# A change to a kernel

A Trainium2 kernel in raw Bass. Each change is traced through the code before it is run; then its result is given, and at the end why.

## The inputs

From the reference program:

~~~python
kernel_name = 'mk_macaron_d1_jaxref_r8_f661d2'
_drawn_inputs = setup_inputs
def setup_inputs(seed: int=0):
    np.random.seed(seed)
    _w = jnp.asarray
    def _L0_attn_setup():
        import jax, jax.numpy as jnp
        import numpy as np
        W_SEG = 256
        R = 4
        H = 16
        key = jax.random.key(seed)
        k0, k1, k2 = jax.random.split(key, 3)
        B, S, Hid = (2, 1024, 128)
        X = jax.random.normal(k0, (B, S, Hid), dtype=jnp.float32)
        Wq = jax.random.normal(k1, (Hid, Hid), dtype=jnp.float32) * 0.02
        bq = jnp.zeros((Hid,), jnp.float32)
        Wkv = jax.random.normal(k2, (Hid, 2 * Hid), dtype=jnp.float32) * 0.02
        bkv = jnp.zeros((2 * Hid,), jnp.float32)
        return {'X': X, 'Wq': Wq, 'bq': bq, 'Wkv': Wkv, 'bkv': bkv}
    _L0_attn_in = _L0_attn_setup()
    def _L0_ffn_setup():
        import jax, jax.numpy as jnp
        import numpy as np
        B, S, D, H, E = (4, 256, 128, 512, 8)
        key = jax.random.key(seed)
        ks = jax.random.split(key, 8)
        s_d = 1.0 / np.sqrt(D)
        s_h = 1.0 / np.sqrt(H)
        return {'x': jax.random.normal(ks[0], (B, S, D), dtype=jnp.float32), 'gate_w': jax.random.uniform(ks[1], (E, D), jnp.float32, -s_d, s_d), 'gate_b': jax.random.uniform(ks[2], (E,), jnp.float32, -s_d, s_d), 'w1': jax.random.uniform(ks[3], (E, H, D), jnp.float32, -s_d, s_d), 'b1': jax.random.uniform(ks[4], (E, H), jnp.float32, -s_d, s_d), 'w2': jax.random.uniform(ks[5], (E, D, H), jnp.float32, -s_h, s_h), 'b2': jax.random.uniform(ks[6], (E, D), jnp.float32, -s_h, s_h)}
    _L0_ffn_in = _L0_ffn_setup()
    _d = {'L0_attn_X': _L0_attn_in['X'], 'L0_attn_Wq': _L0_attn_in['Wq'], 'L0_attn_bq': _L0_attn_in['bq'], 'L0_attn_Wkv': _L0_attn_in['Wkv'], 'L0_attn_bkv': _L0_attn_in['bkv'], 'L0_ffn_gate_w': _L0_ffn_in['gate_w'], 'L0_ffn_gate_b': _L0_ffn_in['gate_b'], 'L0_ffn_w1': _L0_ffn_in['w1'], 'L0_ffn_b1': _L0_ffn_in['b1'], 'L0_ffn_w2': _L0_ffn_in['w2'], 'L0_ffn_b2': _L0_ffn_in['b2']}
    _x0 = _d['L0_attn_X']
    _d['L0_attn_X'] = jax.random.normal(jax.random.fold_in(jax.random.key(seed), 1), (32, 256, 128), dtype=_x0.dtype)
    del _x0
    return _d
def setup_inputs(seed=0):
    import zlib
    import numpy as np
    out = dict(_drawn_inputs(seed))
    spreads = {'L0_attn_bq': (0.0, 0.8), 'L0_attn_bkv': (0.0, 0.1)}
    factors = {'L0_attn_Wq': 8.0, 'L0_attn_Wkv': 2.919}
    for name, (base, spread) in spreads.items():
        noise = np.random.default_rng([zlib.crc32(name.encode()), seed]).standard_normal(out[name].shape)
        drawn = base * np.exp(spread * noise) if base else spread * noise
        out[name] = jnp.asarray(drawn.astype(out[name].dtype))
    for name, factor in factors.items():
        out[name] = (out[name] * factor).astype(out[name].dtype)
    return out
~~~

## The kernel

This version passes the check below. Parts that the changes do not touch are left out, as marked.

~~~python
from contextlib import ExitStack
import numpy as np
import concourse.bass as bass
from concourse import mybir
ALU = mybir.AluOpType
ACT = mybir.ActivationFunctionType
AX = mybir.AxisListType
ENGINE = mybir.EngineType
F32 = mybir.dt.float32
BF16 = mybir.dt.bfloat16
I32 = mybir.dt.int32
U32 = mybir.dt.uint32
P = 128
HEADS, HEAD_DIM, R = 16, 8, 4
CLASS_HEADS = HEADS // R
CLASS_CH = CLASS_HEADS * HEAD_DIM
ROWS = CLASS_HEADS // 2
PAIR = 2 * (HEAD_DIM + 1)
TOKENS_MAX = 8192
REGION = TOKENS_MAX // P + 1
SLOTS_MAX = 40
C_IDENT, C_TRI, C_IOTA, C_LOWER, C_HEAD, C_SLOT, C_REGION, C_EXPERT, C_END = (
# ... lines 23 to 36 left out
def macaron_kernel(nc, x, w_qkv, b_qkv, gate_w, gate_b, w1, b1, w2, b2, consts, out):
    TOKENS, D = x.shape
    E = gate_w.shape[1]
    HID = w1.shape[2]
    HC = HID // P
    CHUNKS = TOKENS // (P * R)
    TILES = TOKENS // P
# ... lines 44 to 47 left out
    LAST = 3
    QUAD, QUADS = 4, 10
    RING = QUAD * QUADS
    WORK = TILES + E - 1
    SLOTS = -(-WORK // QUAD) * QUAD
# ... lines 53 to 61 left out
    def table_slots(k):
        return -(-spans[k][1] // QUAD) * QUAD - spans[k][0]
    W = D + 8
    C_MEAN, C_RSTD, C_TOKEN = D, D + 1, D + 7
    STATS = 6
    OUT_W = D + STATS
    NOBODY = 1 << 20
    PACK = HID + HC + D
    WEIGHT_SLOTS = 6
    HC_ACT = 3
    SEQ = P // 2
    EPS = 1e-5
    SCALE = float(1.0 / np.sqrt(HEAD_DIM))
    QKV = 3 * CLASS_CH
    TG_MAX = max(chunks for _, chunks in groups.values()) * R
    sorted_rows = nc.dram_tensor("sorted_rows", ((1 + E * REGION) * P, W), F32, kind="Internal").ap()
    sorted_tiles = sorted_rows.rearrange("(n p) w -> n p w", p=P)
    x1 = nc.dram_tensor("x1", (TOKENS, OUT_W), F32, kind="Internal").ap()
# ... lines 80 to 85 left out
    TN_MAX = max(norms.values()) * R
    STEPS = range(-3, CHUNKS + 2)
# ... lines 88 to 91 left out
    def stream_bank(n):
        return n % 2 if stream[n][0] == "ffn0" else 0
# ... lines 94 to 104 left out
    RANK_TILE = 14
    def number(f, i):
        return f * WORK + i
    def ring(f, i):
        return (f * SLOTS + i) % RING
    def quad_of(f, i):
        return (f * SLOTS + i) // QUAD % QUADS
    def quad_count(f, i):
        q = (f * SLOTS + i) // QUAD
        return sum(min(QUAD, WORK - (m * QUAD) % SLOTS) for m in range(q % QUADS, q + 1, QUADS))
    def ring_before(f, i):
        s = f * SLOTS + i + QUAD - 1 - RING
        if s < 0:
            return None
        return (s // SLOTS, min(s % SLOTS, WORK - 1))
    with ExitStack() as ctx:
        def sb(name, shape, dt=F32):
            return ctx.enter_context(nc.sbuf_tensor(name, shape, dt))
        def sem(name):
            return ctx.enter_context(nc.semaphore(name))
        bank = [ctx.enter_context(nc.psum_tensor(f"bank{i}", [P, 512], F32)) for i in range(8)]
        cst = sb("cst", [P, C_END])
        ident = cst[:, C_IDENT:C_IDENT + P]
# ... lines 128 to 138 left out
        w2_sb = sb("w2_sb", [P, E, HC, D])
# ... lines 140 to 174 left out
        before = sb("before", [P, E + 1])
# ... lines 176 to 183 left out
        tile_of = [sb(f"tile_of{f}", [P, SLOTS], I32) for f in range(2)]
        expert_of = [sb(f"expert_of{f}", [P, SLOTS], I32) for f in range(2)]
        pad_row = [sb(f"pad_row{f}", [P, E], I32) for f in range(2)]
        tile_rows = sb("tile_rows", [P, RING, W])
        tile_no = tile_rows[:].bitcast(U32)[:, :, C_TOKEN:C_TOKEN + 1]
        y_rows = sb("y_rows", [P, RING, OUT_W])
        stage_w = sb("stage_w", [P, WEIGHT_SLOTS, PACK])
        x_stage = sb("x_stage", [P, 2, D])
        xT = sb("xT", [P, 2, P])
        hT = sb("hT", [P, 2, HC, P])
        residual = sb("residual", [P, 2, D])
        V_SLOTS = 3
        qkv = sb("qkv", [P, R, QKV])
        qk = sb("qk", [P, 2, R, CLASS_CH])
        q_by_class = sb("q_by_class", [P, R, P])
        k_by_head = sb("k_by_head", [P, CLASS_HEADS, P])
        v_pairs = sb("v_pairs", [P, V_SLOTS, R, ROWS, 2, PAIR])
# ... lines 201 to 207 left out
        pack_loaded, w2_loaded = sem("pack_loaded"), sem("w2_loaded")
# ... lines 209 to 214 left out
        var_ready, std_ready, rstd_ready = sem("var_ready"), sem("std_ready"), sem("rstd_ready")
        xc_done, xc_copied = sem("xc_done"), sem("xc_copied")
        logits_done, logits_taken = sem("logits_done"), sem("logits_taken")
        onehot_ready, ranks_done = sem("onehot_ready"), sem("ranks_done")
        routed, tabled = sem("routed"), sem("tabled")
        landed = [sem(f"landed{s}") for s in range(2)]
        pads_stored = sem("pads_stored")
        rows_loaded = [sem(f"rows_loaded{q}") for q in range(QUADS)]
        w_staged = [sem(f"w_staged{w}") for w in range(WEIGHT_SLOTS)]
        x_staged, xT_done, xT_copied = sem("x_staged"), sem("xT_done"), sem("xT_copied")
        h_a_done, h_v_done, relu_a, relu_v = sem("h_a_done"), sem("h_v_done"), sem("relu_a"), sem("relu_v")
        y_done, residual_ready, y_ready = sem("y_done"), sem("residual_ready"), sem("y_ready")
        y_summed = sem("y_summed")
        qkv_done, qkv_scaled, qk_ready, v_ready = sem("qkv_done"), sem("qkv_scaled"), sem("qk_ready"), sem("v_ready")
        qkT_done, q_ready, k_ready = sem("qkT_done"), sem("q_ready"), sem("k_ready")
        scores_done, shifted, exp_done = sem("scores_done"), sem("shifted"), sem("exp_done")
        probsT_done, probsT_copied = sem("probsT_done"), sem("probsT_copied")
        ctx_done, ctx_used, x2_ready = sem("ctx_done"), sem("ctx_used"), sem("x2_ready")
        block = ctx.enter_context(nc.Block())
        def logits_bank(k):
            return 2 + k[1] % 2 if k[0] == 0 else 3
        def ranks_of(k):
            n = (groups[k][1] * R + 1) * E
            if k[0] == 0:
                return bank[6 + k[1] % 2][:, 0:n]
            if k[1] == LAST:
                return bank[7][:, 0:n]
            at = groups[k][1] * R * E
            return bank[3][:, at:at + n]
        def wait_landed(eng, q):
            for m in (q - 1, q):
                if m >= 0:
                    eng.wait_ge(landed[m % 2], 16 * (m // 2 + 1))
        def load4(eng, which, table, i, top):
            _, values = nc.values_load_multi_w_load_instructions(
                table[0:1, i:i + QUAD], engines=(which,), min_val=0, max_val=top,
                skip_runtime_bounds_check_because="list_tiles makes them, within the tables for any routing")
            return values
        @block.sync
        def _(sp):
            for c in range(CHUNKS):
                sp.dma_start(x_sb[:, c * R:(c + 1) * R, 0:D], x_chunks[:, c]).then_inc(x_loaded[c], 16)
            sp.dma_start(w_pack[:, :, 0:HID], w1).then_inc(pack_loaded, 16)
            sp.dma_start(w_pack[:, :, HID:HID + HC], b1.rearrange("p (e c) -> p e c", c=HC)).then_inc(pack_loaded, 16)
            sp.dma_start(w_pack[:, :, HID + HC:PACK], b2.partition_broadcast(P)).then_inc(pack_loaded, 16)
            sp.dma_start(w2_sb[:], w2).then_inc(w2_loaded, 16)
            sp.wait_ge(fillers_made, 2)
            sp.dma_start(sorted_tiles[0], filler[:]).then_inc(fillers_stored, 16)
            sp.wait_ge(fillers_stored, 16)
            sp.wait_ge(pack_loaded, 48)
            def load_rows(f, i, n):
                before_these = ring_before(f, i)
                if before_these:
                    wait_landed(sp, pool_no["out", *before_these])
                at = load4(sp, ENGINE.SP, tile_of[f], i, E * REGION)
                for j in range(n):
                    s = ring(f, i + j)
                    sp.dma_start(tile_rows[:, s:s + 1, :],
                                 sorted_tiles[bass.ds(at[j], 1)].rearrange("n p w -> p n w")
                                 ).then_inc(rows_loaded[quad_of(f, i)], 16)
            def stage_weights(f, i, n):
                expert = load4(sp, ENGINE.SP, expert_of[f], i, E - 1)
                for j in range(n):
                    m = number(f, i + j)
                    if m >= WEIGHT_SLOTS:
                        freed = m - WEIGHT_SLOTS + 1
                        sp.wait_ge(h_v_done, freed)
                        sp.wait_ge(relu_a, freed)
                        sp.wait_ge(relu_v, freed)
                        sp.wait_ge(residual_ready, freed)
                    w = m % WEIGHT_SLOTS
                    sp.dma_start(stage_w[:, w:w + 1, :],
                                 w_pack[:, bass.ds(expert[j], 1), :]).then_inc(w_staged[w], 16)
            def store_pads(f):
                sp.wait_ge(tabled, list_no[f, LAST] + 1)
                for i in range(0, E, QUAD):
                    at = load4(sp, ENGINE.SP, pad_row[f], i, (1 + (E - 1) * REGION) * P + TOKENS)
                    for j in range(QUAD):
                        sp.dma_start(sorted_rows[bass.ds(at[j], P), :], filler[:]).then_inc(pads_stored, 16)
            for f in range(2):
                for g in range(1, LAST + 1):
                    lo, hi = spans[f, g]
                    quads = [(i, min(QUAD, hi - i)) for i in range(lo, hi, QUAD)]
                    sp.wait_ge(tabled, list_no[f, g] + 1)
                    stage_weights(f, *quads[0])
                    wait_landed(sp, pool_no["rows", (f, g), groups[f, g][1] * R - 1])
                    if g == LAST:
                        sp.wait_ge(pads_stored, 16 * E * (f + 1))
                    load_rows(f, *quads[0])
                    for q in range(1, len(quads) + 1):
                        if q < len(quads):
                            load_rows(f, *quads[q])
                        if q >= 2:
                            stage_weights(f, *quads[q - 1])
                        if g == LAST - 1 and q == len(quads):
                            store_pads(f)
                if f == 0:
                    wait_landed(sp, pool_no["out", 0, WORK - 1])
                    for c in range(CHUNKS):
                        sp.dma_start(x_sb[:, c * R:(c + 1) * R, 0:OUT_W], x1_chunks[:, c]).then_inc(x_loaded[c], 16)
            wait_landed(sp, pool_no["out", 1, WORK - 1])
        @block.gpsimd
        def _(pool):
# ... lines 318 to 325 left out
            nc.gpsimd.memset(v_pairs[:], 0.0).then_inc(blocks_cleared, 1)
            pool.wait_ge(blocks_cleared, 2)
            for h in range(2):
                s = slice(h * SEQ, (h + 1) * SEQ)
                at = h * (HEAD_DIM + 1) + HEAD_DIM
                for slot in range(V_SLOTS):
                    columns = v_pairs[s, slot, :, :, :, at:at + 1].rearrange("p r w b o -> p r (w b o)")
                    nc.gpsimd.memset(columns, 1.0).then_inc(blocks_cleared, 1)
            pool.wait_ge(blocks_cleared, 2 + 2 * V_SLOTS)
            pool.wait_ge(numbered, 2)
            for q, item in enumerate(pool_order):
                if item[0] == "rows":
                    _, k, t = item
                    if t == 0:
                        pool.wait_ge(routed, phase_no[k] + 1)
                    if q >= 2:
                        pool.wait_ge(landed[q % 2], 16 * (q // 2))
                    pool.indirect_dma_start(
                        out=sorted_rows, out_offset=bass.IndirectOffsetOnAxis(ap=rows[k][:, t:t + 1], axis=0),
                        in_=x_sb[:, groups[k][0] * R + t, :], in_offset=None).then_inc(landed[q % 2], 16)
                else:
                    _, f, i = item
                    s = ring(f, i)
                    pool.wait_ge(y_ready, number(f, i) + 1)
                    pool.wait_ge(landed[q % 2], 16 * (q // 2))
                    pool.indirect_dma_start(
                        out=(x1, out)[f], out_offset=bass.IndirectOffsetOnAxis(ap=tile_no[:, s, :], axis=0),
                        in_=y_rows[:, s, 0:(OUT_W, D)[f]], in_offset=None, bounds_check=TOKENS - 1,
                        oob_is_err=False).then_inc(landed[q % 2], 16)
        @block.scalar
        def _(act):
            act.dma_start(cst[:], consts).then_inc(consts_loaded, 16)
            act.dma_start(gate_sb[:], gate_w).then_inc(weights_loaded, 16)
            act.dma_start(gate_b_sb[:], gate_b.partition_broadcast(P)).then_inc(weights_loaded, 16)
            act.dma_start(wqkv_sb[:], w_qkv).then_inc(weights_loaded, 16)
            act.dma_start(bqkv_sb[:], b_qkv.partition_broadcast(P)).then_inc(weights_loaded, 16)
            def deviation(step):
                act.wait_ge(var_ready, norm_no[step] + 1)
                n = norms[step] * R
                nc.scalar.activation(std[:, 0:n], var[:, 0:n], ACT.Sqrt, bias=eps[:]).then_inc(std_ready, 1)
            def copy_chunk(use, c):
                n = stream_no[use, c]
                act.wait_ge(xc_done, n + 1)
                nc.scalar.activation(xc_T[:, n % 2, :, :], bank[stream_bank(n)][:, :], ACT.Copy).then_inc(xc_copied, 1)
            def experts(f, chores):
                def copy_xT(i):
                    n = number(f, i)
                    act.wait_ge(xT_done, n + 1)
                    nc.scalar.activation(xT[:, n % 2, :], bank[6][:, n % 2 * P:(n % 2 + 1) * P],
                                         ACT.Copy).then_inc(xT_copied, 1)
                def relu(i):
                    n = number(f, i)
                    act.wait_ge(h_a_done, n + 1)
                    for c in range(HC_ACT):
                        bias = stage_w[:, n % WEIGHT_SLOTS, HID + c:HID + c + 1]
                        last = nc.scalar.activation(hT[:, n % 2, c, :], bank[n % 2][:, c * P:(c + 1) * P], ACT.Relu,
                                                    bias=bias)
                    last.then_inc(relu_a, 1)
                copy_xT(0)
                for i in range(WORK):
                    relu(i)
                    if i + 1 < WORK:
                        copy_xT(i + 1)
                    if i in chores:
                        chores[i]()
            def attention_step(j):
                if 0 <= j + 2 < CHUNKS:
                    n = j + 2
                    act.wait_ge(qkv_done, n + 1)
                    if n >= 1:
                        act.wait_ge(v_ready, n)
                    for r in range(R):
                        i = n * R + r
                        last = nc.scalar.activation(qkv[:, r, :], bank[1][:, r * QKV:(r + 1) * QKV], ACT.Copy,
                                                    scale=rstd_a[:, i:i + 1])
                    last.then_inc(qkv_scaled, 1)
                if j + 3 < CHUNKS:
                    copy_chunk("attn", j + 3)
                if 0 <= j < CHUNKS:
                    for s in range(2):
                        act.wait_ge(probsT_done, 2 * j + s + 1)
                        nc.scalar.activation(probsT[:, 4 * s:4 * s + 4, :], bank[6 + s][:, :],
                                             ACT.Copy).then_inc(probsT_copied, 1)
                if 0 <= j - 2:
                    copy_chunk("ffn1", j - 2)
                if 0 <= j + 2 < CHUNKS:
                    act.wait_ge(qkT_done, j + 3)
                    for r in range(R):
                        s = slice(r * CLASS_CH, (r + 1) * CLASS_CH)
                        last = nc.scalar.activation(q_by_class[s, r, :], bank[2][s, 0:P], ACT.Copy)
                    last.then_inc(q_ready, 1)
                    for h in range(CLASS_HEADS):
                        last = nc.scalar.activation(k_by_head[:, h, :], bank[2][:, P:2 * P], ACT.Copy,
                                                    scale=head_mask[:, h:h + 1])
                    last.then_inc(k_ready, 1)
                if 0 <= j + 1 < CHUNKS:
                    for s in range(2):
                        act.wait_ge(shifted, 2 * (j + 1) + s + 1)
                        part = probs[:, (j + 1) % 2, 2 * s:2 * s + 2, :]
                        nc.scalar.activation(part, part, ACT.Exp, scale=SCALE).then_inc(exp_done, 1)
            act.wait_ge(eps_made, 1)
            for c in range(CHUNKS):
                copy_chunk("ffn0", c)
                for g, (at, chunks) in enumerate(groups[0, g] for g in range(LAST + 1)):
                    if c == min(at + chunks, CHUNKS - 1):
                        deviation(("ffn0", at))
            act.wait_ge(pack_loaded, 48)
            experts(0, {})
            act.wait_ge(blocks_cleared, 2 + 2 * V_SLOTS)
            copy_chunk("attn", 0)
            deviation(("attn", 0))
            deviation(("attn", 2))
            for j in STEPS:
# ... lines 439 to 446 left out
        def _(dve):
            count = [0]
            def done(ins):
                count[0] += 1
                return ins.then_inc(v_done, 1)
            def own():
                dve.wait_ge(v_done, count[0])
# ... lines 454 to 456 left out
            def centre():
                dve.wait_ge(means_done, 1)
                nc.vector.tensor_tensor(gate_c[:], gate_sb[:], bank[4][:, 0:E], ALU.subtract).then_inc(centred, 1)
                nc.vector.tensor_tensor(wqkv_c[:].rearrange("p r n -> p (r n)"),
                                        wqkv_sb[:].rearrange("p r n -> p (r n)"), bank[5][:, 0:R * QKV],
                                        ALU.subtract).then_inc(centred, 1)
            def moments(use, c):
                for i in range(c * R, (c + 1) * R):
                    done(nc.vector.bn_stats(stats[use][:, i, :], x_sb[:, i, 0:D]))
            def variance(step):
# ... lines 467 to 483 left out
                nc.vector.scalar_tensor_tensor(out=var[:, 0:n], in0=m2[:, 0:n], scalar=1.0 / D, in1=square[:, 0:n],
                                               op0=ALU.mult, op1=ALU.add).then_inc(var_ready, 1)
            def invert(step):
                use, at = step
                n = norms[step] * R
                dve.wait_ge(std_ready, norm_no[step] + 1)
                nc.vector.reciprocal(rstd[use][:, at * R:at * R + n], std[:, 0:n]).then_inc(rstd_ready, 1)
                dve.wait_ge(rstd_ready, norm_no[step] + 1)
            def per_expert(ap, w):
                return ap.unsqueeze(1).to_broadcast([P, w, ap.shape[1]])
            def per_token(ap, w=E):
                return ap.unsqueeze(2).to_broadcast([P, ap.shape[1], w])
            def logits_of(k):
                n = groups[k][1] * R
                return bank[logits_bank(k)][:, 0:n * E].rearrange("p (t e) -> p t e", e=E)
            def take_logits(k):
                n = groups[k][1] * R
                dve.wait_ge(logits_done, sum(groups[k]) + k[0] * CHUNKS)
                done(nc.vector.tensor_copy(raw[:, 0:n], logits_of(k)))
                own()
                dve.sem_inc(logits_taken, 1)
            def pick(k, taken=False):
                at, chunks = groups[k]
                n = chunks * R
                some = slice(0, n)
                scale = rstd[f"ffn{k[0]}"][:, at * R:at * R + n]
                if taken:
                    own()
                    done(nc.vector.tensor_tensor(logits[:, some], raw[:, some], per_token(scale), ALU.mult))
                else:
                    dve.wait_ge(logits_done, sum(groups[k]) + k[0] * CHUNKS)
                    own()
                    done(nc.vector.tensor_tensor(logits[:, some], logits_of(k), per_token(scale), ALU.mult))
                    own()
                    dve.sem_inc(logits_taken, 1)
                yield
                own()
                done(nc.vector.tensor_tensor(logits[:, some], logits[:, some], per_expert(gate_b_sb[:], n), ALU.add))
                yield
                own()
                done(nc.vector.tensor_reduce(top[:, some], logits[:, some], AX.X, ALU.max))
                yield
                own()
                done(nc.vector.tensor_tensor(hit[:, some], logits[:, some], per_token(top[:, some]), ALU.is_ge))
                yield
                own()
                done(nc.vector.tensor_tensor(hit[:, some], hit[:, some], per_expert(expert_iota, n), ALU.mult))
                yield
                own()
                done(nc.vector.tensor_reduce(first[:, some], hit[:, some], AX.X, ALU.min))
                yield
                own()
                if phase_no[k]:
                    dve.wait_ge(ranks_done, phase_no[k])
                nc.vector.tensor_tensor(onehot[:, some], per_expert(expert_iota, n), per_token(first[:, some]),
                                        ALU.is_equal).then_inc(onehot_ready, 1)
                yield
            def place_rows(k):
                n = groups[k][1] * R
                t = slice(0, n)
                base = region_row if k[1] == 0 else next_row[phases[phase_no[k] - 1]][:]
                dve.wait_ge(ranks_done, phase_no[k] + 1)
                ranks = ranks_of(k).rearrange("p (t e) -> p t e", e=E)
                own()
                done(nc.vector.tensor_tensor(place[:, t], ranks[:, 0:n, :], per_expert(base, n), ALU.add))
                done(nc.vector.tensor_tensor(next_row[k][:], ranks[:, n, :], base, ALU.add))
                yield
                own()
                done(nc.vector.tensor_tensor(place[:, t], place[:, t], onehot[:, t], ALU.mult))
                yield
                own()
                done(nc.vector.tensor_reduce(rows_f[:, t], place[:, t], AX.X, ALU.add))
                yield
                own()
                nc.vector.tensor_copy(rows[k][:], rows_f[:, t]).then_inc(routed, 1)
                yield
            def list_tiles(k):
# ... lines 561 to 611 left out
                own()
                dve.sem_inc(tabled, 1)
                yield
            def whole(steps):
                for _ in steps:
                    pass
            def experts(f, chores):
                def stage(i):
                    n, s = number(f, i), ring(f, i)
                    dve.wait_ge(rows_loaded[quad_of(f, i)], 16 * quad_count(f, i))
                    if n >= 2:
                        dve.wait_ge(xT_done, n - 1)
                    nc.vector.tensor_scalar(x_stage[:, n % 2, :], tile_rows[:, s, 0:D], tile_rows[:, s, C_MEAN:C_MEAN + 1],
                                            tile_rows[:, s, C_RSTD:C_RSTD + 1], ALU.subtract,
                                            ALU.mult).then_inc(x_staged, 1)
                def relu(i):
                    n = number(f, i)
                    dve.wait_ge(h_v_done, n + 1)
                    for c in range(HC_ACT, HC):
                        bias = stage_w[:, n % WEIGHT_SLOTS, HID + c:HID + c + 1]
                        last = nc.vector.tensor_scalar(hT[:, n % 2, c, :],
                                                       bank[2 + n % 2][:, (c - HC_ACT) * P:(c - HC_ACT + 1) * P],
                                                       bias, 0.0, ALU.add, ALU.max)
                    last.then_inc(relu_v, 1)
                def add_residual(i):
                    n, s = number(f, i), ring(f, i)
                    dve.wait_ge(w_staged[n % WEIGHT_SLOTS], 16 * (n // WEIGHT_SLOTS + 1))
                    nc.vector.scalar_tensor_tensor(
                        out=residual[:, n % 2, :], in0=stage_w[:, n % WEIGHT_SLOTS, HID + HC:PACK], scalar=0.5,
                        in1=tile_rows[:, s, 0:D], op0=ALU.mult, op1=ALU.add).then_inc(residual_ready, 1)
                def take_output(i):
                    n, s = number(f, i), ring(f, i)
                    dve.wait_ge(y_done, n + 1)
                    dve.wait_ge(residual_ready, n + 1)
                    summed = y_summed if f == 0 else y_ready
                    nc.vector.scalar_tensor_tensor(
                        out=y_rows[:, s, 0:D], in0=bank[4 + n % 2][:, 0:D], scalar=0.5, in1=residual[:, n % 2, :],
                        op0=ALU.mult, op1=ALU.add).then_inc(summed, 1)
                def take_moments(i):
                    n, s = number(f, i), ring(f, i)
                    dve.wait_ge(y_summed, n + 1)
                    nc.vector.bn_stats(y_rows[:, s, D:OUT_W], y_rows[:, s, 0:D]).then_inc(y_ready, 1)
                stage(0)
                stage(1)
                for i in range(WORK):
                    relu(i)
                    if i + 2 < WORK:
                        stage(i + 2)
                    if i >= 1:
                        take_output(i - 1)
                    if i >= 2:
                        dve.wait_ge(y_summed if f == 0 else y_ready, number(f, i - 1))
                    add_residual(i)
                    if f == 0 and i >= 1:
                        take_moments(i - 1)
                    for step in chores.get(i, ()):
                        next(step)
                take_output(WORK - 1)
                if f == 0:
                    take_moments(WORK - 1)
            def attention_step(j):
                if 0 <= j + 2 < CHUNKS:
                    n = j + 2
                    dve.wait_ge(qkv_scaled, n + 1)
                    nc.vector.tensor_tensor(qk[:].rearrange("p s r n -> p r s n"),
                                            qkv[:, :, 0:2 * CLASS_CH].rearrange("p r (s n) -> p r s n", s=2),
                                            bqkv_sb[:, :, 0:2 * CLASS_CH].rearrange("p r (s n) -> p r s n", s=2),
                                            ALU.add).then_inc(qk_ready, 1)
                    for b in range(2):
                        s = slice(b * SEQ, (b + 1) * SEQ)
                        for h in range(2):
                            col = h * (HEAD_DIM + 1)
                            def pair(ap):
                                return ap[s, :, 2 * CLASS_CH:].rearrange("p r (w h d) -> p r w h d", h=2,
                                                                         d=HEAD_DIM)[:, :, :, h, :]
                            last = nc.vector.tensor_tensor(
                                v_pairs[h * SEQ:(h + 1) * SEQ, n % V_SLOTS, :, :, b, col:col + HEAD_DIM],
                                pair(qkv), pair(bqkv_sb), ALU.add)
                    last.then_inc(v_ready, 1)
                if 0 <= j - 1 < CHUNKS:
                    n = j - 1
                    dve.wait_ge(ctx_done, n + 1)
                    got = bank[6][:, 0:R * ROWS * PAIR].rearrange("p (w d) -> p w d", d=HEAD_DIM + 1)
                    done(nc.vector.reciprocal(inv_sum[:], got[:, :, HEAD_DIM]))
                    own()
                    nc.vector.tensor_tensor(attended[:], got[:, :, 0:HEAD_DIM],
                                            inv_sum[:].unsqueeze(2).to_broadcast([P, R * CLASS_HEADS, HEAD_DIM]),
                                            ALU.mult).then_inc(ctx_used, 1)
                    dve.wait_ge(ctx_used, n + 1)
                    chunk = x_sb[:, n * R:(n + 1) * R, :]
                    mine = bass.AP(chunk.tensor, chunk.offset,
                                   [chunk.ap[0], [W + HEAD_DIM, R], [R * HEAD_DIM, CLASS_HEADS], [1, HEAD_DIM]])
                    nc.vector.tensor_tensor(mine, mine, attended[:].rearrange("p (r h) d -> p r h d", r=R),
                                            ALU.add).then_inc(x2_ready, 1)
                    dve.wait_ge(x2_ready, n + 1)
                    moments("ffn1", n)
                if 0 <= j + 1 < CHUNKS:
                    n = j + 1
                    for s in range(2):
                        dve.wait_ge(scores_done, 2 * n + s + 1)
                        sc = bank[4 + s][:, :].rearrange("p (h q) -> p h q", q=SEQ)
                        m = row_max[:, 8 * s:8 * s + 8]
                        done(nc.vector.tensor_reduce(m, sc, AX.X, ALU.max))
                        own()
                        nc.vector.tensor_tensor(
                            probs[:, n % 2, 2 * s:2 * s + 2, :].rearrange("p r (h q) -> p (r h) q", q=SEQ), sc,
                            m.unsqueeze(2).to_broadcast([P, 8, SEQ]), ALU.subtract).then_inc(shifted, 1)
            def first_moments(lo, hi):
                for c in range(lo, hi):
                    dve.wait_ge(x_loaded[c], 16)
                    moments("ffn0", c)
# ... lines 723 to 744 left out
            variance(("ffn0", 12))
            whole(list_tiles((0, 2)))
            invert(("ffn0", 12))
            whole(pick((0, 3)))
            whole(place_rows((0, 3)))
            whole(list_tiles((0, 3)))
            dve.wait_ge(pack_loaded, 48)
            experts(0, {})
            for c in range(2):
                dve.wait_ge(x_loaded[c], 32)
            variance(("attn", 0))
            invert(("attn", 0))
            for c in range(2, CHUNKS):
# ... lines 758 to 779 left out
            def inverted():
                invert(("ffn1", groups[last][0]))
                yield
# ... lines 783 to 791 left out
        def _(pe):
            def transpose_chunk(use, c):
# ... lines 794 to 796 left out
                else:
                    pe.wait_ge(x_loaded[c], 16 if use == "ffn0" else 32)
                depth = 2 if use == "ffn0" else 1
                if n >= depth:
# ... lines 801 to 805 left out
            def gate(f, c):
                n = stream_no[f"ffn{f}", c]
                k = next(k for k in phases if k[0] == f and groups[k][0] <= c < sum(groups[k]))
                pe.wait_ge(xc_copied, n + 1)
                for r in range(R):
                    t = (c - groups[k][0]) * R + r
                    last = nc.tensor.matmul(bank[logits_bank(k)][:, t * E:(t + 1) * E], xc_T[:, n % 2, r, :], gate_c[:],
                                            start=True, stop=True)
                last.then_inc(logits_done, 1)
            def rank(k):
# ... lines 816 to 818 left out
                for t in range(n):
# ... lines 820 to 822 left out
                    if t == 0:
                        nc.tensor.matmul(at[:, 0:n * E], tri[:], onehot[:, 0:n].rearrange("p t e -> p (t e)"),
                                         start=False, stop=False, skip_group_check=True)
                last.then_inc(ranks_done, 1)
            def experts(f, chores):
                def transpose_x(i):
                    n = number(f, i)
                    pe.wait_ge(x_staged, n + 1)
                    nc.tensor.transpose(bank[6][:, n % 2 * P:(n % 2 + 1) * P], x_stage[:, n % 2, :],
                                        ident).then_inc(xT_done, 1)
                def hidden(i):
                    n = number(f, i)
                    w = n % WEIGHT_SLOTS
                    pe.wait_ge(w_staged[w], 16 * (n // WEIGHT_SLOTS + 1))
                    pe.wait_ge(xT_copied, n + 1)
                    for c in range(HC):
                        mine = bank[n % 2][:, c * P:(c + 1) * P]
                        if c >= HC_ACT:
                            mine = bank[2 + n % 2][:, (c - HC_ACT) * P:(c - HC_ACT + 1) * P]
                        last = nc.tensor.matmul(mine, stage_w[:, w, c * P:(c + 1) * P], xT[:, n % 2, :], start=True,
                                                stop=True)
                        if c == HC_ACT - 1:
                            last.then_inc(h_a_done, 1)
                    last.then_inc(h_v_done, 1)
                def output(i, expert):
                    n = number(f, i)
                    if n >= 2:
                        pe.wait_ge(y_ready, n - 1)
                    for c in range(HC):
                        if c in (0, HC_ACT):
                            pe.wait_ge(relu_a if c == 0 else relu_v, n + 1)
                        last = nc.tensor.matmul(bank[4 + n % 2][:, 0:D], hT[:, n % 2, c, :],
                                                w2_sb[:, bass.ds(expert, 1), c, :], start=(c == 0), stop=(c == HC - 1))
                    last.then_inc(y_done, 1)
                listed = {spans[k][0]: list_no[k] for k in spans if k[0] == f}
                transpose_x(0)
                for i in range(WORK):
                    hidden(i)
                    if i + 1 < WORK:
                        transpose_x(i + 1)
                    if i >= 1:
                        output(i - 1, of_quad[(i - 1) % QUAD])
                    if i % QUAD == 0:
                        if i in listed:
                            pe.wait_ge(tabled, listed[i] + 1)
                        of_quad = load4(pe, ENGINE.PE, expert_of[f], i, E - 1)
                    if i in chores:
                        chores[i]()
                output(WORK - 1, of_quad[(WORK - 1) % QUAD])
            def attention_step(j):
                if 0 <= j + 2 < CHUNKS:
                    n = j + 2
                    m = stream_no["attn", n]
                    pe.wait_ge(xc_copied, m + 1)
                    if n >= 1:
# ... lines 878 to 939 left out
            nc.tensor.matmul(bank[5][:, 0:R * QKV], average[:], wqkv_sb[:].rearrange("p r n -> p (r n)"), start=True,
                             stop=True).then_inc(means_done, 1)
            for c in range(CHUNKS + 1):
                if c < CHUNKS:
# ... lines 944 to 966 left out
def kernel(L0_attn_X, L0_attn_Wq, L0_attn_bq, L0_attn_Wkv, L0_attn_bkv, L0_ffn_gate_w, L0_ffn_gate_b,
# ... lines 968 to 973 left out
    def by_class(w, parts):
        w = np.asarray(w).reshape(-1, parts, CLASS_HEADS, R, HEAD_DIM)
        return w.transpose(0, 3, 1, 2, 4).reshape(-1, R, parts * CLASS_CH)
# ... lines 977 to 990 left out
    for name, a in arrays.items():
        a = np.ascontiguousarray(a)
        maps[f"in_{name}"] = a
        args.append(nc.dram_tensor(f"in_{name}", a.shape, mybir.dt.from_np(a.dtype), kind="ExternalInput").ap())
    args.append(nc.dram_tensor("out_x", arrays["x"].shape, F32, kind="ExternalOutput").ap())
# ... lines 996 to 999 left out
~~~

## The check

Each version is built for the chip and then run in the instruction-level simulator with its race detector on. The run must end, and the outputs must be finite and agree with the reference within bounds. A version can fail by a data race, a semaphore race, a deadlock, NaN or inf, wrong values, a read of memory that it has not written, or a refusal by the build. The simulator fills memory that was never written with NaN and refuses most reads of bytes that still belong to an earlier tile.

## Change 1, to the kernel above

~~~diff
--- before.py
+++ after.py
@@ -68,7 +68,9 @@
     NOBODY = 1 << 20
     PACK = HID + HC + D
     WEIGHT_SLOTS = 6
-    HC_ACT = 3
+    AHEAD = 2
+    DEEP = 4
+    HIDDEN = 3
     SEQ = P // 2
     EPS = 1e-5
     SCALE = float(1.0 / np.sqrt(HEAD_DIM))
@@ -188,9 +190,9 @@
         tile_no = tile_rows[:].bitcast(U32)[:, :, C_TOKEN:C_TOKEN + 1]
         y_rows = sb("y_rows", [P, RING, OUT_W])
         stage_w = sb("stage_w", [P, WEIGHT_SLOTS, PACK])
-        x_stage = sb("x_stage", [P, 2, D])
-        xT = sb("xT", [P, 2, P])
-        hT = sb("hT", [P, 2, HC, P])
+        x_stage = sb("x_stage", [P, DEEP, D])
+        xT = sb("xT", [P, DEEP, P])
+        hT = sb("hT", [P, HIDDEN, HC, P])
         residual = sb("residual", [P, 2, D])
         V_SLOTS = 3
         qkv = sb("qkv", [P, R, QKV])
@@ -222,7 +224,7 @@
         rows_loaded = [sem(f"rows_loaded{q}") for q in range(QUADS)]
         w_staged = [sem(f"w_staged{w}") for w in range(WEIGHT_SLOTS)]
         x_staged, xT_done, xT_copied = sem("x_staged"), sem("xT_done"), sem("xT_copied")
-        h_a_done, h_v_done, relu_a, relu_v = sem("h_a_done"), sem("h_v_done"), sem("relu_a"), sem("relu_v")
+        h_done, relu_done = sem("h_done"), sem("relu_done")
         y_done, residual_ready, y_ready = sem("y_done"), sem("residual_ready"), sem("y_ready")
         y_summed = sem("y_summed")
         qkv_done, qkv_scaled, qk_ready, v_ready = sem("qkv_done"), sem("qkv_scaled"), sem("qk_ready"), sem("v_ready")
@@ -238,7 +240,7 @@
             if k[0] == 0:
                 return bank[6 + k[1] % 2][:, 0:n]
             if k[1] == LAST:
-                return bank[7][:, 0:n]
+                return bank[3][:, 0:n]
             at = groups[k][1] * R * E
             return bank[3][:, at:at + n]
         def wait_landed(eng, q):
@@ -278,9 +280,8 @@
                     m = number(f, i + j)
                     if m >= WEIGHT_SLOTS:
                         freed = m - WEIGHT_SLOTS + 1
-                        sp.wait_ge(h_v_done, freed)
-                        sp.wait_ge(relu_a, freed)
-                        sp.wait_ge(relu_v, freed)
+                        sp.wait_ge(h_done, freed)
+                        sp.wait_ge(relu_done, freed)
                         sp.wait_ge(residual_ready, freed)
                     w = m % WEIGHT_SLOTS
                     sp.dma_start(stage_w[:, w:w + 1, :],
@@ -346,7 +347,7 @@
                 else:
                     _, f, i = item
                     s = ring(f, i)
-                    pool.wait_ge(y_ready, number(f, i) + 1)
+                    pool.wait_ge(y_ready if f == 0 else y_summed, number(f, i) + 1)
                     pool.wait_ge(landed[q % 2], 16 * (q // 2))
                     pool.indirect_dma_start(
                         out=(x1, out)[f], out_offset=bass.IndirectOffsetOnAxis(ap=tile_no[:, s, :], axis=0),
@@ -368,24 +369,16 @@
                 act.wait_ge(xc_done, n + 1)
                 nc.scalar.activation(xc_T[:, n % 2, :, :], bank[stream_bank(n)][:, :], ACT.Copy).then_inc(xc_copied, 1)
             def experts(f, chores):
-                def copy_xT(i):
-                    n = number(f, i)
-                    act.wait_ge(xT_done, n + 1)
-                    nc.scalar.activation(xT[:, n % 2, :], bank[6][:, n % 2 * P:(n % 2 + 1) * P],
-                                         ACT.Copy).then_inc(xT_copied, 1)
                 def relu(i):
                     n = number(f, i)
-                    act.wait_ge(h_a_done, n + 1)
-                    for c in range(HC_ACT):
-                        bias = stage_w[:, n % WEIGHT_SLOTS, HID + c:HID + c + 1]
-                        last = nc.scalar.activation(hT[:, n % 2, c, :], bank[n % 2][:, c * P:(c + 1) * P], ACT.Relu,
-                                                    bias=bias)
-                    last.then_inc(relu_a, 1)
-                copy_xT(0)
+                    act.wait_ge(h_done, n + 1)
+                    for c in range(HC):
+                        last = nc.scalar.activation(hT[:, n % HIDDEN, c, :], bank[n % HIDDEN][:, c * P:(c + 1) * P],
+                                                    ACT.Relu,
+                                                    bias=stage_w[:, n % WEIGHT_SLOTS, HID + c:HID + c + 1])
+                    last.then_inc(relu_done, 1)
                 for i in range(WORK):
                     relu(i)
-                    if i + 1 < WORK:
-                        copy_xT(i + 1)
                     if i in chores:
                         chores[i]()
             def attention_step(j):
@@ -429,7 +422,6 @@
                 for g, (at, chunks) in enumerate(groups[0, g] for g in range(LAST + 1)):
                     if c == min(at + chunks, CHUNKS - 1):
                         deviation(("ffn0", at))
-            act.wait_ge(pack_loaded, 48)
             experts(0, {})
             act.wait_ge(blocks_cleared, 2 + 2 * V_SLOTS)
             copy_chunk("attn", 0)
@@ -619,54 +611,52 @@
                 def stage(i):
                     n, s = number(f, i), ring(f, i)
                     dve.wait_ge(rows_loaded[quad_of(f, i)], 16 * quad_count(f, i))
-                    if n >= 2:
-                        dve.wait_ge(xT_done, n - 1)
-                    nc.vector.tensor_scalar(x_stage[:, n % 2, :], tile_rows[:, s, 0:D], tile_rows[:, s, C_MEAN:C_MEAN + 1],
-                                            tile_rows[:, s, C_RSTD:C_RSTD + 1], ALU.subtract,
-                                            ALU.mult).then_inc(x_staged, 1)
-                def relu(i):
+                    if n >= DEEP:
+                        dve.wait_ge(xT_done, n + 1 - DEEP)
+                    nc.vector.tensor_scalar(x_stage[:, n % DEEP, :], tile_rows[:, s, 0:D],
+                                            tile_rows[:, s, C_MEAN:C_MEAN + 1], tile_rows[:, s, C_RSTD:C_RSTD + 1],
+                                            ALU.subtract, ALU.mult).then_inc(x_staged, 1)
+                def copy_xT(i):
                     n = number(f, i)
-                    dve.wait_ge(h_v_done, n + 1)
-                    for c in range(HC_ACT, HC):
-                        bias = stage_w[:, n % WEIGHT_SLOTS, HID + c:HID + c + 1]
-                        last = nc.vector.tensor_scalar(hT[:, n % 2, c, :],
-                                                       bank[2 + n % 2][:, (c - HC_ACT) * P:(c - HC_ACT + 1) * P],
-                                                       bias, 0.0, ALU.add, ALU.max)
-                    last.then_inc(relu_v, 1)
+                    dve.wait_ge(xT_done, n + 1)
+                    nc.vector.tensor_copy(xT[:, n % DEEP, :], bank[6 + n % 2][:, 0:P]).then_inc(xT_copied, 1)
                 def add_residual(i):
                     n, s = number(f, i), ring(f, i)
-                    dve.wait_ge(w_staged[n % WEIGHT_SLOTS], 16 * (n // WEIGHT_SLOTS + 1))
+                    w = n % WEIGHT_SLOTS
+                    dve.wait_ge(w_staged[w], 16 * (n // WEIGHT_SLOTS + 1))
+                    if n >= 2:
+                        dve.wait_ge(y_summed, n - 1)
                     nc.vector.scalar_tensor_tensor(
-                        out=residual[:, n % 2, :], in0=stage_w[:, n % WEIGHT_SLOTS, HID + HC:PACK], scalar=0.5,
+                        out=residual[:, n % 2, :], in0=stage_w[:, w, HID + HC:PACK], scalar=0.5,
                         in1=tile_rows[:, s, 0:D], op0=ALU.mult, op1=ALU.add).then_inc(residual_ready, 1)
                 def take_output(i):
                     n, s = number(f, i), ring(f, i)
                     dve.wait_ge(y_done, n + 1)
                     dve.wait_ge(residual_ready, n + 1)
-                    summed = y_summed if f == 0 else y_ready
                     nc.vector.scalar_tensor_tensor(
                         out=y_rows[:, s, 0:D], in0=bank[4 + n % 2][:, 0:D], scalar=0.5, in1=residual[:, n % 2, :],
-                        op0=ALU.mult, op1=ALU.add).then_inc(summed, 1)
+                        op0=ALU.mult, op1=ALU.add).then_inc(y_summed, 1)
                 def take_moments(i):
                     n, s = number(f, i), ring(f, i)
                     dve.wait_ge(y_summed, n + 1)
                     nc.vector.bn_stats(y_rows[:, s, D:OUT_W], y_rows[:, s, 0:D]).then_inc(y_ready, 1)
-                stage(0)
-                stage(1)
-                for i in range(WORK):
-                    relu(i)
-                    if i + 2 < WORK:
-                        stage(i + 2)
-                    if i >= 1:
-                        take_output(i - 1)
-                    if i >= 2:
-                        dve.wait_ge(y_summed if f == 0 else y_ready, number(f, i - 1))
-                    add_residual(i)
-                    if f == 0 and i >= 1:
-                        take_moments(i - 1)
+                for i in range(DEEP):
+                    stage(i)
+                for i in range(AHEAD):
+                    copy_xT(i)
+                for i in range(WORK + AHEAD):
+                    if i + AHEAD < WORK:
+                        copy_xT(i + AHEAD)
+                    if i + DEEP < WORK:
+                        stage(i + DEEP)
+                    if i < WORK:
+                        add_residual(i)
+                    if i >= AHEAD:
+                        take_output(i - AHEAD)
+                    if f == 0 and i >= AHEAD + 1:
+                        take_moments(i - AHEAD - 1)
                     for step in chores.get(i, ()):
                         next(step)
-                take_output(WORK - 1)
                 if f == 0:
                     take_moments(WORK - 1)
             def attention_step(j):
@@ -748,7 +738,6 @@
             whole(pick((0, 3)))
             whole(place_rows((0, 3)))
             whole(list_tiles((0, 3)))
-            dve.wait_ge(pack_loaded, 48)
             experts(0, {})
             for c in range(2):
                 dve.wait_ge(x_loaded[c], 32)
@@ -828,47 +817,51 @@
                 def transpose_x(i):
                     n = number(f, i)
                     pe.wait_ge(x_staged, n + 1)
-                    nc.tensor.transpose(bank[6][:, n % 2 * P:(n % 2 + 1) * P], x_stage[:, n % 2, :],
-                                        ident).then_inc(xT_done, 1)
+                    if n >= 2:
+                        pe.wait_ge(xT_copied, n - 1)
+                    nc.tensor.transpose(bank[6 + n % 2][:, 0:P], x_stage[:, n % DEEP, :], ident).then_inc(xT_done, 1)
                 def hidden(i):
                     n = number(f, i)
                     w = n % WEIGHT_SLOTS
                     pe.wait_ge(w_staged[w], 16 * (n // WEIGHT_SLOTS + 1))
                     pe.wait_ge(xT_copied, n + 1)
+                    if n >= HIDDEN:
+                        pe.wait_ge(relu_done, n + 1 - HIDDEN)
                     for c in range(HC):
-                        mine = bank[n % 2][:, c * P:(c + 1) * P]
-                        if c >= HC_ACT:
-                            mine = bank[2 + n % 2][:, (c - HC_ACT) * P:(c - HC_ACT + 1) * P]
-                        last = nc.tensor.matmul(mine, stage_w[:, w, c * P:(c + 1) * P], xT[:, n % 2, :], start=True,
+                        last = nc.tensor.matmul(bank[n % HIDDEN][:, c * P:(c + 1) * P],
+                                                stage_w[:, w, c * P:(c + 1) * P], xT[:, n % DEEP, :], start=True,
                                                 stop=True)
-                        if c == HC_ACT - 1:
-                            last.then_inc(h_a_done, 1)
-                    last.then_inc(h_v_done, 1)
-                def output(i, expert):
+                    last.then_inc(h_done, 1)
+                def output(i):
                     n = number(f, i)
                     if n >= 2:
-                        pe.wait_ge(y_ready, n - 1)
+                        pe.wait_ge(y_summed, n - 1)
+                    pe.wait_ge(relu_done, n + 1)
                     for c in range(HC):
-                        if c in (0, HC_ACT):
-                            pe.wait_ge(relu_a if c == 0 else relu_v, n + 1)
-                        last = nc.tensor.matmul(bank[4 + n % 2][:, 0:D], hT[:, n % 2, c, :],
-                                                w2_sb[:, bass.ds(expert, 1), c, :], start=(c == 0), stop=(c == HC - 1))
+                        last = nc.tensor.matmul(bank[4 + n % 2][:, 0:D], hT[:, n % HIDDEN, c, :],
+                                                w2_sb[:, bass.ds(expert[i], 1), c, :], start=(c == 0), stop=(c == HC - 1))
                     last.then_inc(y_done, 1)
                 listed = {spans[k][0]: list_no[k] for k in spans if k[0] == f}
-                transpose_x(0)
+                expert = {}
+                def load_experts(i):
+                    if i in listed:
+                        pe.wait_ge(tabled, listed[i] + 1)
+                    for j, value in enumerate(load4(pe, ENGINE.PE, expert_of[f], i, E - 1)):
+                        expert[i + j] = value
+                for i in range(AHEAD):
+                    transpose_x(i)
                 for i in range(WORK):
                     hidden(i)
-                    if i + 1 < WORK:
-                        transpose_x(i + 1)
-                    if i >= 1:
-                        output(i - 1, of_quad[(i - 1) % QUAD])
+                    if i + AHEAD < WORK:
+                        transpose_x(i + AHEAD)
+                    if i >= AHEAD:
+                        output(i - AHEAD)
                     if i % QUAD == 0:
-                        if i in listed:
-                            pe.wait_ge(tabled, listed[i] + 1)
-                        of_quad = load4(pe, ENGINE.PE, expert_of[f], i, E - 1)
+                        load_experts(i)
                     if i in chores:
                         chores[i]()
-                output(WORK - 1, of_quad[(WORK - 1) % QUAD])
+                for i in range(WORK - AHEAD, WORK):
+                    output(i)
             def attention_step(j):
                 if 0 <= j + 2 < CHUNKS:
                     n = j + 2
~~~

### Trace

1. The diff in order.
   - Constants: `HC_ACT` goes; `AHEAD = 2`, `DEEP = 4`, `HIDDEN = 3` come.
   - SBUF: `x_stage` and `xT` get 4 slots, `hT` gets 3; `residual` keeps 2.
   - Semaphores: `h_a_done`/`h_v_done` become `h_done`, `relu_a`/`relu_v` become `relu_done`.
   - `ranks_of`: the LAST phase of f = 1 moves from bank 7 to bank 3.
   - SP `stage_weights`: waits on `h_done`, `relu_done`, `residual_ready`.
   - Pool output: waits on `y_ready` for f = 0, `y_summed` for f = 1.
   - ScalarE: `copy_xT` goes, relu covers all HC pieces from `bank[n % HIDDEN]`; a `pack_loaded` wait goes.
   - VectorE: relu goes, `copy_xT` comes; `add_residual` gains a wait inside; new loop order; a `pack_loaded` wait goes.
   - TensorE: transposes in banks 6 and 7, hidden in banks 0 to 2, output lags by 2, expert values kept in a dict.

2. Shapes and space. HID = 512 gives HC = 4, so `bank[n % HIDDEN][:, c * P:(c + 1) * P]` ends at column 512, exactly one bank. SBUF growth per partition is 2·128·4 = 1024 bytes for `x_stage`, 1024 for `xT`, and 4·128·4 = 2048 for `hT`: 4 KiB. Some buffers are left out, so no total can be formed. `nc.vector.tensor_copy(xT[...], bank[6 + n % 2][:, 0:P])` reads fp32 PSUM and writes SBUF, which VectorE may do. Every printed use of the removed names is replaced.

3. Do the removed `pack_loaded` waits expose the bias? ScalarE reads `stage_w[:, w, HID + c]` after `h_done >= n + 1`. TensorE increments that after `pe.wait_ge(w_staged[w], 16 * (n // WEIGHT_SLOTS + 1))`, and SP itself waits for `pack_loaded` 48 before it stages from `w_pack`. VectorE waits on `w_staged` in `add_residual`. That chain covers both readers.

4. Do the new banks meet earlier users on entry to `experts(0)`? Bank 2 held even-group logits, read in `pick` or `take_logits` and followed by `own()`. Banks 6 and 7 held ranks, read in `place_rows`, followed by `own()`. TensorE's first transpose needs `x_staged >= 1`, issued on VectorE after those waits; `hidden(2)` needs `xT_copied >= 3`, later still. Those entries are ordered.

5. Ring depths. `transpose_x(2)` reuses bank 6 and waits `xT_copied >= 1`, the copy of tile 0. `stage(4)` reuses `x_stage` slot 0 and waits `xT_done >= 1`. `hidden(3)` reuses bank 0 and waits `relu_done >= 1`. `copy_xT(4)` rewrites `xT` slot 0; its wait `xT_done >= 5` is met by `transpose_x(4)`, issued after `hidden(0)` to `hidden(2)`. The Trainium skill states that matmuls start and complete in program order, so `hidden(0)` has read slot 0. `relu(3)` rewrites `hT` slot 0 after `h_done >= 4`; `hidden(3)` is issued after `output(0)` in trip 2, so that order closes it too.

6. VectorE's loop, by hand for f = 0, where n = i. Each trip issues, in order, `copy_xT(i + 2)`, `stage(i + 4)`, `add_residual(i)`, `take_output(i - 2)` when `i >= AHEAD`, `take_moments(i - 3)` when i >= 3.
   - Prologue: stages 0 to 3, copies 0 and 1. `x_staged` = 4, `xT_copied` = 2. TensorE issues transposes 0 and 1 first, so both copies proceed.
   - Trip 0: `copy_xT(2)` needs `xT_done >= 3`; TensorE gives it after `hidden(0)`. `stage(4)`, then `add_residual(0)` without a `y_summed` wait: `residual_ready` = 1. No output.
   - Trip 1: `copy_xT(3)` needs `xT_done >= 4`, given after `hidden(1)`. `stage(5)`, then `add_residual(1)`: `residual_ready` = 2. No output, since 1 < AHEAD.
   - Trip 2: `copy_xT(4)` needs `xT_done >= 5`. TensorE's `hidden(2)` needs `xT_copied >= 3` and has no relu wait; `transpose_x(4)` needs `x_staged >= 5` and `xT_copied >= 3`. All are met. `stage(6)` needs `xT_done >= 3`.

7. Does `add_residual(2)` get through? It has `if n >= 2: dve.wait_ge(y_summed, n - 1)`, that is `y_summed >= 1`. The only printed increment of `y_summed` is `op1=ALU.add).then_inc(y_summed, 1)` in `take_output`. The first such call is `take_output(0)`, issued when i = 2, and in the loop body it stands below `add_residual(i)`. So the first increment is behind the wait on the same VectorE stream.

8. Could another engine or an earlier call supply that 1? Trips 0 and 1 call no `take_output`, and the prologue calls only `stage` and `copy_xT`. Chores run at the end of a trip, and `experts(0, {})` has none. The skill describes the VectorE queue as strict FIFO, so `take_output(0)` cannot overtake the wait. In the earlier order `take_output(i - 1)` stood before the `y_summed` wait; the lag is now 2 and the wait precedes it. At n = 2 the value stays 0 for ever.

9. What the others do then. TensorE issues `output(0)`, since n < 2 and `relu_done >= 1` comes from ScalarE. In trip 3 it runs `hidden(3)` with `xT_copied >= 4`, `transpose_x(5)` with `x_staged >= 6` and `xT_copied >= 4`, then `output(1)`. `hidden(4)` needs `xT_copied >= 5`, which trip 2's copy gave; `transpose_x(6)` also finds its inputs. `output(2)` then waits for `y_summed >= 1` and stops. SP stops on `residual_ready >= 3` once it needs `stage_w` slot 2 again. Pool waits for `y_ready >= 1`. None of them increments `y_summed`.

10. Remaining places, briefly. The wait is also tight later: a middle trip i = 30 would need `y_summed >= 29` with only outputs 0 to 27 issued, so 28. Pool's f = 1 wait `y_summed >= WORK + i + 1` matches a count carried over from f = 0. The last trips would issue `take_output(WORK - 1)` at i = WORK + 1 and `take_moments(WORK - 1)` after the loop, so those counts are complete. The bank 3 ranks for f = 1 share a bank with the logits; `rank` and the chore placement are partly left out, so that cannot be settled, and it lies after the stall.

11. Weighing. The entries and ring reuses traced before trip 2 are ordered. The self-wait in `add_residual(2)` is met on every schedule: VectorE waits for an increment that only its own later instruction makes, before any output row is produced. The unsettled bank 3 question comes later. A hang in the first expert phase is the forecast.

Verdict before the run: it deadlocks (chance of passing: 2 in 100).

### Result

The version deadlocked.

~~~text
DeadlockException: Deadlock detected!
simulate(): machine quiescent with 18 timeline(s) still parked — deadlock:
  core 0 I-15684: parked on SemWait { wait: SyncWait { sync_type: semaphore, id: 165, ant_name: Some("residual_ready"), wait_mode: sem_ge_imm, wait_value: Some(3), wait_reg: None }, receive_overhead_ns: 0 }
  core 0 I-3264: parked on SemWait { wait: SyncWait { sync_type: semaphore, id: 166, ant_name: Some("y_ready"), wait_mode: sem_ge_imm, wait_value: Some(1), wait_reg: None }, receive_overhead_ns: 8 }
  core 0 I-4367: parked on SemWait { wait: SyncWait { sync_type: semaphore, id: 162, ant_name: Some("h_done"), wait_mode: sem_ge_imm, wait_value: Some(6), wait_reg: None }, receive_overhead_ns: 8 }
[cut]
~~~

## Trying a fix

Step 7 found it: SP's `residual_ready` 3, Pool's `y_ready` 1 and ScalarE's `h_done` 6 all trail the wait in `add_residual(2)`; the list is cut. A sibling circular wait sits in SP, where `stage_weights(f, *quads[0])` precedes the rows that `stage(i + DEEP)` needs.

~~~diff
--- before.py
+++ after.py
@@ -298,9 +298,9 @@
                     quads = [(i, min(QUAD, hi - i)) for i in range(lo, hi, QUAD)]
                     sp.wait_ge(tabled, list_no[f, g] + 1)
-                    stage_weights(f, *quads[0])
                     wait_landed(sp, pool_no["rows", (f, g), groups[f, g][1] * R - 1])
                     if g == LAST:
                         sp.wait_ge(pads_stored, 16 * E * (f + 1))
                     load_rows(f, *quads[0])
+                    stage_weights(f, *quads[0])
                     for q in range(1, len(quads) + 1):
                         if q < len(quads):
@@ -650,8 +650,8 @@
                     if i + DEEP < WORK:
                         stage(i + DEEP)
+                    if i >= AHEAD:
+                        take_output(i - AHEAD)
                     if i < WORK:
                         add_residual(i)
-                    if i >= AHEAD:
-                        take_output(i - AHEAD)
                     if f == 0 and i >= AHEAD + 1:
                         take_moments(i - AHEAD - 1)
~~~

`take_output(n - 2)` now supplies `y_summed` n - 1 before `add_residual(n)`. At a later group's first tile lo, `stage(lo)` runs in trip lo - 4, while the weights need `residual_ready` lo - 2; loading rows first removes that second circle. Counts and space stay. The risk is f = 1: left-out chores and `pool_order` must route the last group early enough for the four-tile lead, and bank 3 is unsettled. Passing is likely. Chance of passing: 80 in 100.

The patched version passed the check.

The run confirms that both circles are gone and that the f = 1 chores and bank 3 hold in the simulator; the patched version was not run on a chip. It cures the fault. The SP hunk was not tested alone. It gives up staging each group's first weights before its rows land. By the code, another place to break that circle is VectorE: `stage` behind `add_residual`, with `DEEP` at 3; this was not run. The `lo - 2` count holds for a first quad of four tiles.

## Why change 1 failed

A wait on an engine's own semaphore passes only if enough increments stand before it in that engine's stream. The rule comes from the code and the Trainium skill's strict FIFO for VectorE. Before the change, `take_output(i - 1)` stood above the wait for i - 1 outputs of the phase. A chip would hang too.

The SP circle follows from the code and was not seen in a run by itself. A load must not be queued behind a wait for work that the consumer does only after that load. For g > 1, with a first quad of at least three tiles, `stage_weights` for m = lo + 2 needs `add_residual(lo - 4)`, which stands below `stage(lo)` in that trip. Before the change, `stage(lo)` ran in trip lo - 2, with `add_residual(lo - 3)` already issued.

The trace in hindsight. The forecast was right. Steps 7 and 8 decided it, and step 9's account of the other engines agrees with the parked waits. The trace did not examine SP's order of `stage_weights` before `load_rows` against the deeper `stage(i + DEEP)`, so it missed the second circle that the patch also removes. Step 10's bank 3 doubt rested on left-out lines. The patched version keeps those ranks in bank 3 and passed, so the simulator raised no objection.

To carry over. When a software pipeline's lag grows, recount for each wait on the engine's own semaphore how many increments stand before it in the stream. Also recount each loader's order against the new prefetch depth.
